# A change to a kernel

A Trainium2 kernel in Tile for eight cores. Each change is traced through the code before it is run; then its result is given, and at the end why.

## The inputs

From the reference program:

~~~python
kernel_name = 'mk_adj_resnorm_d1_adj_r2_6542ea'
_drawn_inputs = setup_float32
def setup_float32(seed: int=0):
    np.random.seed(seed)
    _w = jnp.asarray
    def _rec_inputs():
        import jax
        import jax.numpy as jnp
        _gk = jax.random.key(0)
        x = -8.776e-05 + 1 * jax.random.normal(jax.random.fold_in(_gk, 1), (10000, 128), jnp.float32)
        _a = jax.random.bernoulli(jax.random.fold_in(_gk, 2), 0.0002, (10000, 10000))
        _a = jnp.logical_or(_a, jnp.eye(10000, dtype=bool))
        _af = _a.astype(jnp.float32)
        _af = _af * jax.random.uniform(jax.random.fold_in(_gk, 3), (10000, 10000), jnp.float32, 0.05, 1)
        adj = _af
        return (x, adj)
    x, adj = _rec_inputs()
    def _L0_gnn_setup():
        import jax, jax.numpy as jnp
        import numpy as np
        N_USER = 10000
        N_ITEM = 10000
        HID = 128
        key = jax.random.key(0)
        k1, k2, k3, k4, k5, k6, k7 = jax.random.split(key, 7)
        scale = 1.0 / np.sqrt(HID)
        return {'user_feat': jax.random.normal(k1, (N_USER, HID), dtype=jnp.float32), 'item_feat': jax.random.normal(k2, (N_ITEM, HID), dtype=jnp.float32), 'adj': jax.random.uniform(k3, (N_USER, N_ITEM), dtype=jnp.float32), 'W_item': jax.random.uniform(k4, (HID, HID), dtype=jnp.float32, minval=-scale, maxval=scale), 'b_item': jax.random.uniform(k5, (HID,), dtype=jnp.float32, minval=-scale, maxval=scale), 'W_user': jax.random.uniform(k6, (HID, HID), dtype=jnp.float32, minval=-scale, maxval=scale), 'b_user': jax.random.uniform(k7, (HID,), dtype=jnp.float32, minval=-scale, maxval=scale)}
    _L0_gnn_all = _L0_gnn_setup()
    _L0_gnn_in = {k: v for k, v in _L0_gnn_all.items() if k in ('item_feat', 'W_item', 'b_item', 'W_user', 'b_user')}
    del _L0_gnn_all
    return {'x': x, 'adj': adj, 'L0_gnn_item_feat': _L0_gnn_in['item_feat'], 'L0_gnn_W_item': _L0_gnn_in['W_item'], 'L0_gnn_b_item': _L0_gnn_in['b_item'], 'L0_gnn_W_user': _L0_gnn_in['W_user'], 'L0_gnn_b_user': _L0_gnn_in['b_user']}
def setup_float32(seed=0):
    import zlib
    import numpy as np
    out = dict(_drawn_inputs(seed))
    spreads = {}
    factors = {}
    for name, (base, spread) in spreads.items():
        noise = np.random.default_rng([zlib.crc32(name.encode()), seed]).standard_normal(out[name].shape)
        drawn = base * np.exp(spread * noise) if base else spread * noise
        out[name] = jnp.asarray(drawn.astype(out[name].dtype))
    for name, factor in factors.items():
        out[name] = (out[name] * factor).astype(out[name].dtype)
    return out
def setup_inputs():
    return {k: jnp.asarray(v).astype(jnp.bfloat16) for k, v in setup_float32(0).items()}
~~~

## The kernel

This version passes the check below.

~~~python
import concourse.bass as bass
import concourse.tile as tile
from concourse import mybir
from concourse.masks import make_identity
from concourse.replica_groups import get_cc_xor_peer_info
BF = mybir.dt.bfloat16
F32 = mybir.dt.float32
U32 = mybir.dt.uint32
ALU = mybir.AluOpType
ACTF = mybir.ActivationFunctionType
ENG = mybir.EngineType
NC = 10
PW = 127
P0 = 1000 - 7 * PW
NQ = 1250
NB = 20
JF = NQ // 64
W = NB * 64
EPS = 1e-5
PIECES = [(0, 3), (3, 6), (6, 8), (8, 10)]
SWAPS = [(0, 2), (2, 4), (4, 6), (6, 8), (8, 10)]
ORDER = [(t[0], int(t[1])) for t in "s0 s1 s2 o0 s3 o1 s4 o2 s5 o3 s6 o4 s7 o5 s8 o6 s9 o7 o8 o9".split()]
GROUPS = {0: [("s", 0, 4)], 2: [("o", 0, 4)], 5: [("s", 4, 8)], 10: [("o", 4, 8)], 13: [("s", 8, 10)]}
LATE = ("o", 8, 10)
CUTS = {18: (0, 10, 20), 19: (0, 10, 20)}
def input_shard_spec():
    return {"adj": (None, "hbm"), "L0_gnn_item_feat": ("hbm", None)}
def kernel(tc, ins, outs):
    nc = tc.nc
    item = ins["L0_gnn_item_feat"]
    adj = ins["adj"].rearrange("(P c) f -> P c f", c=NC)
    x = ins["x"].rearrange("(P c) d -> P (c d)", c=NC)
    out = outs[0].rearrange("(P c) d -> P c d", c=NC)
    with (
        tc.sbuf_pool(name="const", bufs=1) as cpool,
        tc.sbuf_pool(name="trp", bufs=4) as tpool,
        tc.sbuf_pool(name="work", bufs=2) as wpool,
        tc.psum_pool(name="acc", bufs=3) as accp,
        tc.psum_pool(name="pst", bufs=2) as pst,
    ):
        w_it = cpool.tile([128, 128], BF, name="w_it")
        w_us = cpool.tile([128, 128], BF, name="w_us")
        b_it = cpool.tile([128, 128], BF, name="b_it")
        b_row = cpool.tile([1, 128], BF, name="b_row")
        b_us = cpool.tile([1, 128], BF, name="b_us")
        ring = cpool.tile([128, 8, 3 * W], BF, name="ring")
        bbuf = {t: [cpool.tile([128, 4, W], BF, name=f"bbuf_{t}{i}") for i in range(2)] for t in "so"}
        it = ring[:, 6:8, :].rearrange("p k f -> p (k f)")[:, 0 : NB * 256].rearrange("p (j d) -> p j d", d=256)
        nc.vector.memset(it[:, JF, :], 0.0)
        nc.vector.memset(bbuf["s"][0][:].bitcast(U32), 0)
        nc.scalar.dma_start(out=w_it[:], in_=ins["L0_gnn_W_item"][:, :])
        for j0, j1 in ((0, 8), (8, JF)):
            for q in range(4):
                src = item[q * NQ + 64 * j0 : q * NQ + 64 * j1, :].rearrange("(j c b) d -> c j (b d)", c=32, b=2)
                nc.sync.dma_start(out=it[32 * q : 32 * q + 32, j0:j1, :], in_=src)
        rest = (NQ - 64 * JF) // 2
        for q in range(4):
            src = item[q * NQ + 64 * JF : (q + 1) * NQ, :].rearrange("(c b) d -> c (b d)", b=2)
            nc.gpsimd.dma_start(out=it[32 * q : 32 * q + rest, JF, :], in_=src)
        nc.gpsimd.dma_start(out=b_row[:], in_=ins["L0_gnn_b_item"].rearrange("(o d) -> o d", o=1))
        pid = nc.partition_id()
        place_o = (pid + 7) % 8
        place_s = (pid + 8 - (pid % 2) * 2) % 8
        base = {"o": place_o * PW, "s": place_s * PW}
        high = {"o": (place_o % 7) * PW + P0, "s": (place_s % 7) * PW + P0}
        full = {"o": pid != 0, "s": pid != 1}
        is0 = pid == 0
        ident = cpool.tile([128, 128], BF, name="ident")
        make_identity(nc, ident[:])
        ones = cpool.tile([1, 128], BF, name="ones")
        nc.gpsimd.memset(ones[:], 1.0)
        eps = cpool.tile([128, 1], F32, name="eps")
        nc.gpsimd.memset(eps[:], EPS)
        xs = cpool.tile([128, NC, 128], BF, name="xs")
        nc.gpsimd.memset(xs[96:128, :, :], 0.0)
        xf = xs[:].rearrange("p c d -> p (c d)")
        nc.gpsimd.dma_start(out=w_us[:], in_=ins["L0_gnn_W_user"][:, :])
        nc.gpsimd.dma_start(out=b_us[:], in_=ins["L0_gnn_b_user"].rearrange("(o d) -> o d", o=1))
        nc.gpsimd.dma_start(out=xf[0:P0, :], in_=x[bass.ds(base["o"], P0), :])
        nc.gpsimd.dma_start(out=xf[P0:PW, :], in_=x[bass.ds(high["o"], PW - P0), :], cond=full["o"])
        def cuts(k):
            c = CUTS.get(k, (0, NB))
            return list(zip(c, c[1:]))
        def place(k, j0, j1):
            return ring[:, k % 8, 192 * j0 : 192 * j1].rearrange("p (g f) -> p g f", g=3)
        for k in range(6):
            nc.gpsimd.memset(place(k, 0, NB)[:, :, NQ:], 0.0)
        for t, i in (("o", 0), ("s", 1), ("o", 1)):
            nc.gpsimd.memset(bbuf[t][i][:].bitcast(U32), 0)
        where = {}
        def load_b(t, c0, c1, eng=nc.sync, after=None):
            i = sum(1 for key in where if key[0] == t and key[1] in starts[t]) % 2
            for c in range(c0, c1):
                where[t, c] = bbuf[t][i][:, c - c0, :]
            for q in range(4):
                for r0, r1, b, kw in ((0, P0 - 96, base[t] + 96, {}), (P0 - 96, PW - 96, high[t], {"cond": full[t]})):
                    d = eng.dma_start(out=bbuf[t][i][32 * q + r0 : 32 * q + r1, 0 : c1 - c0, 0:NQ],
                                      in_=adj[bass.ds(b, r1 - r0), c0:c1, q * NQ : (q + 1) * NQ], **kw)
                    if after is not None:
                        tc.add_manual_dep(d.ins, after.ins.name,
                                          mybir.DependencyInfo(mybir.DependencyClass.Sync, mybir.DependencyReason.DATA),
                                          reason="not before its time")
        starts = {t: {c0 for g in [*GROUPS.values(), [LATE]] for u, c0, _ in g if u == t} for t in "so"}
        def load(k):
            if k >= len(ORDER):
                return
            for g in GROUPS.get(k, ()):
                load_b(*g)
            t, c = ORDER[k]
            for j0, j1 in cuts(k):
                dst = place(k, j0, j1)
                f0, f1 = 64 * j0, min(64 * j1, NQ)
                if j0 and j1 == NB:
                    nc.gpsimd.memset(dst[:, :, f1 - f0 :], 0.0)
                for q in range(4):
                    src = adj[bass.ds(base[t], 96), c, q * NQ + f0 : q * NQ + f1].rearrange("(g r) f -> r g f", r=32)
                    nc.sync.dma_start(out=dst[32 * q : 32 * q + 32, :, 0 : f1 - f0], in_=src)
        def transpose_to(dst, srcs):
            ps = pst.tile([128, 1024], BF, name="ps_t")
            for i, s in enumerate(srcs):
                nc.tensor.transpose(ps[:, 128 * i : 128 * i + 128], s, ident[:])
            nc.scalar.copy(dst, ps[:, : 128 * len(srcs)])
        wT = cpool.tile([128, 256], BF, name="wT")
        h = cpool.tile([128, 2 * NB, 128], BF, name="h")
        xT = cpool.tile([128, NC, 128], BF, name="xT")
        res = cpool.tile([128, NC, 128], BF, name="res")
        mine = cpool.tile([128, NC, 128], BF, name="mine")
        theirs = cpool.tile([128, NC, 128], BF, name="theirs")
        every = cpool.tile([128, 7, NC, 128], BF, name="every")
        with tc.collective(replica_groups=[list(range(8))], shared_outs=[theirs[:], every[:]],
                           sems=len(SWAPS) + len(PIECES)) as cc:
            itv = it.rearrange("p j (b d) -> p (j b) d", b=2)
            def make_h():
                transpose_to(wT[:, 0:128], [w_it[:]])
                ps = pst.tile([128, 512], F32, name="ps_h")
                nc.tensor.matmul(ps[:, 0:128], ones[:], b_row[:], start=True, stop=True)
                nc.scalar.copy(b_it[:], ps[:, 0:128])
                held = []
                for k in range(0, 2 * NB + 8, 8):
                    if k < 2 * NB:
                        itT = wpool.tile([128, 1024], BF, name="itT")
                        transpose_to(itT[:], [itv[:, k + i, :] for i in range(8)])
                        held.append((k, itT))
                    if k == 0:
                        continue
                    k0, it0 = held.pop(0)
                    for m in range(0, 8, 4):
                        ps = pst.tile([128, 512], F32, name="ps_h")
                        for i in range(4):
                            nc.tensor.matmul(ps[:, 128 * i : 128 * (i + 1)], it0[:, 128 * (m + i) : 128 * (m + i + 1)],
                                             wT[:, 0:128], start=True, stop=True)
                        nc.vector.tensor_tensor(h[:, k0 + m : k0 + m + 4, :], ps[:].rearrange("p (a d) -> p a d", d=128),
                                                b_it[:].unsqueeze(1).to_broadcast([128, 4, 128]), op=ALU.add)
                for k in (6, 7):
                    nc.gpsimd.memset(place(k, 0, NB)[:, :, NQ:], 0.0)
            def make_xT():
                transpose_to(wT[:, 128:256], [w_us[:]])
                for c0, c1 in ((0, 5), (5, 10)):
                    transpose_to(xT[:, c0:c1, :].rearrange("p a d -> p (a d)"), [xs[:, c, :] for c in range(c0, c1)])
            hv = h[:].rearrange("p (j b) d -> p j b d", b=2)
            def swap(si):
                c0, c1 = SWAPS[si]
                sem = cc.sems[si]
                for arm in tc.SwitchCoreId([ENG.Pool], n=128):
                    peer = get_cc_xor_peer_info(arm.logical, 1)
                    cc.remote_dma(theirs[:, c0:c1, :], mine[:, c0:c1, :], remote_sem=sem,
                                  pid=peer.peer_pid, routing_id=peer.peer_routing_id,
                                  dma_engine_mask=peer.peer_dma_mask)
                    cc.wait_inc(sem, bin(peer.peer_dma_mask).count("1"), acquire=[theirs[:, c0:c1, :]])
            def send(pi):
                c0, c1 = PIECES[pi]
                sem = cc.sems[len(SWAPS) + pi]
                for arm in tc.SwitchCoreId([ENG.Pool], n=128):
                    rank = arm.logical % 8
                    if rank:
                        peer = get_cc_xor_peer_info(arm.logical, rank)
                        cc.remote_dma(every[:, rank - 1, c0:c1, :], res[:, c0:c1, :], remote_sem=sem,
                                      pid=peer.peer_pid, routing_id=peer.peer_routing_id,
                                      dma_engine_mask=peer.peer_dma_mask)
                    else:
                        got = sum(bin(get_cc_xor_peer_info(arm.logical + r, r).peer_dma_mask).count("1")
                                  for r in range(1, 8))
                        cc.wait_inc(sem, got, acquire=[every[:, :, c0:c1, :]])
            def store(pi):
                c0, c1 = PIECES[pi]
                last = pi == len(PIECES) - 1
                nc.sync.dma_start(out=out[0 : 7 * PW, c0:c1, :].rearrange("(r p) c d -> p r (c d)", p=PW),
                                  in_=every[0:PW, :, c0:c1, :].rearrange("p r c d -> p r (c d)"), cond=is0)
                (nc.scalar if last else nc.sync).dma_start(out=out[7 * PW : 1000, c0:c1, :], in_=res[0:P0, c0:c1, :], cond=is0)
            def finish_steps(ci, acc):
                last = ci == NC - 1
                y = wpool.tile([128, 128], F32, name="y")
                st = wpool.tile([128, 6], F32, name="st")
                mv = wpool.tile([128, 2], F32, name="mv")
                rstd = wpool.tile([128, 2], F32, name="rstd")
                yield nc.vector.scalar_tensor_tensor(y[:], acc[:, 0:128], 0.0, xs[:, ci, :], op0=ALU.max, op1=ALU.add)
                yield nc.vector.bn_stats(st[:], y[:])
                nc.vector.bn_aggr(mv[:], st[:])
                nc.scalar.activation(rstd[:, 0:1], mv[:, 1:2], ACTF.Sqrt, bias=eps[:], scale=1.0)
                yield mv
                nc.vector.reciprocal(rstd[:, 0:1], rstd[:, 0:1])
                if last:
                    nc.vector.tensor_scalar(res[:, ci, :], y[:], mv[:, 0:1], rstd[:, 0:1],
                                            op0=ALU.subtract, op1=ALU.mult)
                else:
                    nc.vector.scalar_tensor_tensor(rstd[:, 1:2], mv[:, 0:1], -1.0, rstd[:, 0:1],
                                                   op0=ALU.mult, op1=ALU.mult)
                    nc.scalar.activation(res[:, ci, :], y[:], ACTF.Identity, bias=rstd[:, 1:2], scale=rstd[:, 0:1])
                for pi, (_, c1) in enumerate(PIECES):
                    if c1 == ci + 1:
                        send(pi)
                        stores.append([pi, 3])
            lns, stores = [], []
            def ln(i=len(ORDER) * 2, late=False):
                if lns and (lns[0][1] < i or lns[0][1] == i and late) and next(lns[0][0], None) is None:
                    lns.pop(0)
            parts = [(k, j0, j1) for k in range(len(ORDER)) for j0, j1 in cuts(k)]
            ts = []
            def flip_b(i):
                lead = 1 if parts[i][0] < 18 <= parts[min(i + 2, len(parts) - 1)][0] else 2
                while len(ts) < min(i + 1 + lead, len(parts)):
                    k, j0, j1 = parts[len(ts)]
                    t = tpool.tile([128, NB, 4, 32], U32, name="t")
                    ts.append(t)
                    a = where[ORDER[k]][:, 64 * j0 : 64 * j1].bitcast(U32)
                    nc.vector.transpose(t[:, 0 : j1 - j0, 3, :], a.rearrange("p (j c) -> p j c", c=32))
            def flip_a(t, k, j0, j1):
                return nc.vector.transpose(t[:, 0 : j1 - j0, 0:3, :].rearrange("p j g r -> p g j r"),
                                    place(k, j0, j1).bitcast(U32).rearrange("p g (j c) -> p g j c", c=32))
            with tc.manual_schedule(engines={ENG.DVE, ENG.PE, ENG.SP}):
                make_h()
                load(0)
                load(1)
                flip_b(-1)
                for i, (k, j0, j1) in enumerate(parts):
                    kind, c = ORDER[k]
                    if j0 == 0:
                        load(k + 2)
                        if k == 2:
                            make_xT()
                        acc = accp.tile([128, 512], F32, name="acc")
                        if kind == "o":
                            nc.tensor.matmul(acc[:, 0:128], ones[:], b_us[:], start=True, stop=False)
                            nc.tensor.matmul(acc[:, 0:128], xT[:, c, :], wT[:, 128:256], start=False, stop=False)
                    for e in stores:
                        e[1] -= 1
                    while stores and stores[0][1] < 0:
                        store(stores.pop(0)[0])
                    if kind == "o" and j1 == NB:
                        nc.tensor.matmul(acc[:, 0:128], ident[:], theirs[:, c, :], start=False, stop=False)
                    t = ts[i]
                    done = flip_a(t, k, j0, j1)
                    if k == 13:
                        load_b(*LATE, eng=nc.gpsimd, after=done)
                    if i < len(parts) - 1:
                        ln(i)
                    flip_b(i)
                    if i < len(parts) - 1:
                        ln(i, True)
                    tv = t[:].rearrange("p j g r -> p j (g r)").bitcast(BF).rearrange("p j (u b) -> p j u b", b=2)
                    for j in range(j0, j1):
                        for b in range(2):
                            nc.tensor.matmul(acc[:, 0:128], tv[:, j - j0, :, b], hv[:, j, b, :],
                                             start=(kind == "s" and j == 0 and b == 0), stop=(j == NB - 1 and b == 1))
                    if j1 == NB and kind == "o":
                        lns.append((finish_steps(c, acc), i + 1))
                    elif j1 == NB:
                        nc.scalar.copy(mine[:, c, :], acc[:, 0:128])
                        for si, (_, c1) in enumerate(SWAPS):
                            if c1 == c + 1:
                                swap(si)
                while lns:
                    ln()
                for pi, _ in stores:
                    store(pi)
~~~

## The check

Each version is built for the chip and then run in the instruction-level simulator with its race detector on. The run must end, and the outputs must be finite and agree with the reference within bounds. A version can fail by a data race, a semaphore race, a deadlock, NaN or inf, wrong values, a read of memory that it has not written, or a refusal by the build. The simulator fills memory that was never written with NaN and refuses most reads of bytes that still belong to an earlier tile. Tile gives a tile its slot at its first write; tiles of one tag take their slots in the order in which the code first writes them, while other ready work may be reordered; a deadlock over slots is found when the kernel is built.

## Change 1, to the kernel above

~~~diff
--- before.py
+++ after.py
@@ -14,15 +14,17 @@
 P0 = 1000 - 7 * PW
 NQ = 1250
 NB = 20
-JF = NQ // 64
+JH = NB // 2
 W = NB * 64
+LEFT = NQ - 32 * 2 * JH
+VALID = [(0, JH, 32), (JH, JH + LEFT % (2 * JH) // 2, LEFT // (2 * JH) + 1), (JH + LEFT % (2 * JH) // 2, NB, LEFT // (2 * JH))]
 EPS = 1e-5
 PIECES = [(0, 3), (3, 6), (6, 8), (8, 10)]
-SWAPS = [(0, 2), (2, 4), (4, 6), (6, 8), (8, 10)]
-ORDER = [(t[0], int(t[1])) for t in "s0 s1 s2 o0 s3 o1 s4 o2 s5 o3 s6 o4 s7 o5 s8 o6 s9 o7 o8 o9".split()]
-GROUPS = {0: [("s", 0, 4)], 2: [("o", 0, 4)], 5: [("s", 4, 8)], 10: [("o", 4, 8)], 13: [("s", 8, 10)]}
-LATE = ("o", 8, 10)
-CUTS = {18: (0, 10, 20), 19: (0, 10, 20)}
+SWAPS = [(0, 2), (2, 4), (4, 6), (6, 8), (9, 10), (8, 9)]
+ORDER = [(t[0], int(t[1])) for t in "s0 s1 s2 o0 s3 o1 s4 o2 s5 o3 s6 o4 s7 o5 s9 o6 s8 o9 o7 o8".split()]
+GROUPS = {0: [("s", 0, 4)], 2: [("o", 0, 4)], 5: [("s", 5, 9)], 10: [("o", 5, 9)]}
+ON_PE = (4, 9)
+CUTS = {18: (0, JH, NB), 19: (0, JH, NB)}
 def input_shard_spec():
     return {"adj": (None, "hbm"), "L0_gnn_item_feat": ("hbm", None)}
 def kernel(tc, ins, outs):
@@ -36,27 +38,32 @@
         tc.sbuf_pool(name="trp", bufs=4) as tpool,
         tc.sbuf_pool(name="work", bufs=2) as wpool,
         tc.psum_pool(name="acc", bufs=3) as accp,
-        tc.psum_pool(name="pst", bufs=2) as pst,
+        tc.psum_pool(name="pst", bufs=3) as pst,
+        tc.psum_pool(name="psh", bufs=2) as psh,
     ):
         w_it = cpool.tile([128, 128], BF, name="w_it")
         w_us = cpool.tile([128, 128], BF, name="w_us")
         b_it = cpool.tile([128, 128], BF, name="b_it")
+        b_part = [cpool.tile([128, 128], BF, name=f"b_part{i}") for i in range(2)]
+        mask = cpool.tile([128, 2], F32, name="mask")
         b_row = cpool.tile([1, 128], BF, name="b_row")
         b_us = cpool.tile([1, 128], BF, name="b_us")
         ring = cpool.tile([128, 8, 3 * W], BF, name="ring")
         bbuf = {t: [cpool.tile([128, 4, W], BF, name=f"bbuf_{t}{i}") for i in range(2)] for t in "so"}
         it = ring[:, 6:8, :].rearrange("p k f -> p (k f)")[:, 0 : NB * 256].rearrange("p (j d) -> p j d", d=256)
-        nc.vector.memset(it[:, JF, :], 0.0)
+        nc.vector.memset(it[:, JH:NB, :].bitcast(U32), 0)
         nc.vector.memset(bbuf["s"][0][:].bitcast(U32), 0)
         nc.scalar.dma_start(out=w_it[:], in_=ins["L0_gnn_W_item"][:, :])
-        for j0, j1 in ((0, 8), (8, JF)):
+        for i, nc_ in ((0, 32), (1, LEFT // (2 * JH))):
             for q in range(4):
-                src = item[q * NQ + 64 * j0 : q * NQ + 64 * j1, :].rearrange("(j c b) d -> c j (b d)", c=32, b=2)
-                nc.sync.dma_start(out=it[32 * q : 32 * q + 32, j0:j1, :], in_=src)
-        rest = (NQ - 64 * JF) // 2
+                i0 = q * NQ + i * 64 * JH
+                src = item[i0 : i0 + nc_ * 2 * JH, :].rearrange("(c i) d -> c (i d)", c=nc_)
+                nc.sync.dma_start(out=it[32 * q : 32 * q + nc_, JH * i : JH * (i + 1), :].rearrange("p j f -> p (j f)"), in_=src)
+        rest = LEFT % (2 * JH)
         for q in range(4):
-            src = item[q * NQ + 64 * JF : (q + 1) * NQ, :].rearrange("(c b) d -> c (b d)", b=2)
-            nc.gpsimd.dma_start(out=it[32 * q : 32 * q + rest, JF, :], in_=src)
+            src = item[(q + 1) * NQ - rest : (q + 1) * NQ, :].rearrange("(o i) d -> o (i d)", o=1)
+            p = 32 * q + LEFT // (2 * JH)
+            nc.gpsimd.dma_start(out=it[p : p + 1, JH : JH + rest // 2, :].rearrange("p j f -> p (j f)"), in_=src)
         nc.gpsimd.dma_start(out=b_row[:], in_=ins["L0_gnn_b_item"].rearrange("(o d) -> o d", o=1))
         pid = nc.partition_id()
         place_o = (pid + 7) % 8
@@ -88,30 +95,35 @@
         for t, i in (("o", 0), ("s", 1), ("o", 1)):
             nc.gpsimd.memset(bbuf[t][i][:].bitcast(U32), 0)
         where = {}
-        def load_b(t, c0, c1, eng=nc.sync, after=None):
+        def load_b(t, c0, c1):
             i = sum(1 for key in where if key[0] == t and key[1] in starts[t]) % 2
             for c in range(c0, c1):
                 where[t, c] = bbuf[t][i][:, c - c0, :]
             for q in range(4):
                 for r0, r1, b, kw in ((0, P0 - 96, base[t] + 96, {}), (P0 - 96, PW - 96, high[t], {"cond": full[t]})):
-                    d = eng.dma_start(out=bbuf[t][i][32 * q + r0 : 32 * q + r1, 0 : c1 - c0, 0:NQ],
+                    nc.sync.dma_start(out=bbuf[t][i][32 * q + r0 : 32 * q + r1, 0 : c1 - c0, 0:NQ],
                                       in_=adj[bass.ds(b, r1 - r0), c0:c1, q * NQ : (q + 1) * NQ], **kw)
-                    if after is not None:
-                        tc.add_manual_dep(d.ins, after.ins.name,
-                                          mybir.DependencyInfo(mybir.DependencyClass.Sync, mybir.DependencyReason.DATA),
-                                          reason="not before its time")
-        starts = {t: {c0 for g in [*GROUPS.values(), [LATE]] for u, c0, _ in g if u == t} for t in "so"}
+        def rows(t):
+            return bbuf[t][0][:].rearrange("p k f -> p (k f)").rearrange("p (h q f) -> p h q f", h=2, q=4)
+        def load_rows(t, c):
+            for i in range(2):
+                f0, f1 = 64 * JH * i, min(64 * JH * (i + 1), NQ)
+                for r0, r1, b, kw in ((0, P0, base[t], {}), (P0, PW, high[t], {"cond": full[t]})):
+                    src = adj[bass.ds(b, r1 - r0), c, :].rearrange("p (q f) -> p q f", q=4)[:, :, f0:f1]
+                    nc.sync.dma_start(out=rows(t)[r0:r1, i, :, 0 : f1 - f0], in_=src, **kw)
+        starts = {t: {c0 for g in GROUPS.values() for u, c0, _ in g if u == t} for t in "so"}
         def load(k):
             if k >= len(ORDER):
                 return
             for g in GROUPS.get(k, ()):
                 load_b(*g)
             t, c = ORDER[k]
+            if c in ON_PE:
+                load_rows(t, c)
+                return
             for j0, j1 in cuts(k):
                 dst = place(k, j0, j1)
                 f0, f1 = 64 * j0, min(64 * j1, NQ)
-                if j0 and j1 == NB:
-                    nc.gpsimd.memset(dst[:, :, f1 - f0 :], 0.0)
                 for q in range(4):
                     src = adj[bass.ds(base[t], 96), c, q * NQ + f0 : q * NQ + f1].rearrange("(g r) f -> r g f", r=32)
                     nc.sync.dma_start(out=dst[32 * q : 32 * q + 32, :, 0 : f1 - f0], in_=src)
@@ -132,27 +144,35 @@
             itv = it.rearrange("p j (b d) -> p (j b) d", b=2)
             def make_h():
                 transpose_to(wT[:, 0:128], [w_it[:]])
-                ps = pst.tile([128, 512], F32, name="ps_h")
+                ps = psh.tile([128, 512], F32, name="ps_h")
                 nc.tensor.matmul(ps[:, 0:128], ones[:], b_row[:], start=True, stop=True)
                 nc.scalar.copy(b_it[:], ps[:, 0:128])
+                biases = [b_it]
+                for m, (_, _, n) in enumerate(VALID[1:]):
+                    nc.vector.tensor_reduce(mask[:, m : m + 1], ident[:].rearrange("p (q c) -> p q c", c=32)[:, :, 0:n],
+                                            axis=mybir.AxisListType.XY, op=ALU.add)
+                    nc.vector.tensor_scalar(b_part[m][:], b_it[:], mask[:, m : m + 1], None, op0=ALU.mult)
+                    biases.append(b_part[m])
                 held = []
                 for k in range(0, 2 * NB + 8, 8):
                     if k < 2 * NB:
-                        itT = wpool.tile([128, 1024], BF, name="itT")
+                        itT = wpool.tile([128, 1024], BF, name="itT", bufs=3)
                         transpose_to(itT[:], [itv[:, k + i, :] for i in range(8)])
                         held.append((k, itT))
                     if k == 0:
                         continue
                     k0, it0 = held.pop(0)
                     for m in range(0, 8, 4):
-                        ps = pst.tile([128, 512], F32, name="ps_h")
+                        ps = psh.tile([128, 512], F32, name="ps_h")
                         for i in range(4):
                             nc.tensor.matmul(ps[:, 128 * i : 128 * (i + 1)], it0[:, 128 * (m + i) : 128 * (m + i + 1)],
                                              wT[:, 0:128], start=True, stop=True)
-                        nc.vector.tensor_tensor(h[:, k0 + m : k0 + m + 4, :], ps[:].rearrange("p (a d) -> p a d", d=128),
-                                                b_it[:].unsqueeze(1).to_broadcast([128, 4, 128]), op=ALU.add)
-                for k in (6, 7):
-                    nc.gpsimd.memset(place(k, 0, NB)[:, :, NQ:], 0.0)
+                        pv = ps[:].rearrange("p (a d) -> p a d", d=128)
+                        for (v0, v1, _), bias in zip(VALID, biases):
+                            a0, a1 = max(2 * v0, k0 + m), min(2 * v1, k0 + m + 4)
+                            if a0 < a1:
+                                nc.vector.tensor_tensor(h[:, a0:a1, :], pv[:, a0 - k0 - m : a1 - k0 - m, :],
+                                                        bias[:].unsqueeze(1).to_broadcast([128, a1 - a0, 128]), op=ALU.add)
             def make_xT():
                 transpose_to(wT[:, 128:256], [w_us[:]])
                 for c0, c1 in ((0, 5), (5, 10)):
@@ -188,7 +208,7 @@
                                   in_=every[0:PW, :, c0:c1, :].rearrange("p r c d -> p r (c d)"), cond=is0)
                 (nc.scalar if last else nc.sync).dma_start(out=out[7 * PW : 1000, c0:c1, :], in_=res[0:P0, c0:c1, :], cond=is0)
             def finish_steps(ci, acc):
-                last = ci == NC - 1
+                last = ci == ORDER[-1][1]
                 y = wpool.tile([128, 128], F32, name="y")
                 st = wpool.tile([128, 6], F32, name="st")
                 mv = wpool.tile([128, 2], F32, name="mv")
@@ -206,11 +226,14 @@
                     nc.vector.scalar_tensor_tensor(rstd[:, 1:2], mv[:, 0:1], -1.0, rstd[:, 0:1],
                                                    op0=ALU.mult, op1=ALU.mult)
                     nc.scalar.activation(res[:, ci, :], y[:], ACTF.Identity, bias=rstd[:, 1:2], scale=rstd[:, 0:1])
-                for pi, (_, c1) in enumerate(PIECES):
-                    if c1 == ci + 1:
-                        send(pi)
-                        stores.append([pi, 3])
+                for pi in whole(PIECES, "done", ci):
+                    send(pi)
+                    stores.append([pi, 3])
             lns, stores = [], []
+            ready = {"done": set(), "s": set()}
+            def whole(groups, kind, c):
+                ready[kind].add(c)
+                return [i for i, (c0, c1) in enumerate(groups) if c0 <= c < c1 and ready[kind] >= set(range(c0, c1))]
             def ln(i=len(ORDER) * 2, late=False):
                 if lns and (lns[0][1] < i or lns[0][1] == i and late) and next(lns[0][0], None) is None:
                     lns.pop(0)
@@ -220,13 +243,17 @@
                 lead = 1 if parts[i][0] < 18 <= parts[min(i + 2, len(parts) - 1)][0] else 2
                 while len(ts) < min(i + 1 + lead, len(parts)):
                     k, j0, j1 = parts[len(ts)]
+                    if ORDER[k][1] in ON_PE:
+                        ts.append(None)
+                        continue
                     t = tpool.tile([128, NB, 4, 32], U32, name="t")
                     ts.append(t)
                     a = where[ORDER[k]][:, 64 * j0 : 64 * j1].bitcast(U32)
-                    nc.vector.transpose(t[:, 0 : j1 - j0, 3, :], a.rearrange("p (j c) -> p j c", c=32))
+                    nc.vector.transpose(t[:, 0 : j1 - j0, 3, :].rearrange("p (h j) r -> p h j r", j=JH),
+                                        a.rearrange("p (h c j) -> p h j c", c=32, j=JH))
             def flip_a(t, k, j0, j1):
-                return nc.vector.transpose(t[:, 0 : j1 - j0, 0:3, :].rearrange("p j g r -> p g j r"),
-                                    place(k, j0, j1).bitcast(U32).rearrange("p g (j c) -> p g j c", c=32))
+                return nc.vector.transpose(t[:, 0 : j1 - j0, 0:3, :].rearrange("p (h j) g r -> p g h j r", j=JH),
+                                           place(k, j0, j1).bitcast(U32).rearrange("p g (h c j) -> p g h j c", c=32, j=JH))
             with tc.manual_schedule(engines={ENG.DVE, ENG.PE, ENG.SP}):
                 make_h()
                 load(0)
@@ -249,26 +276,39 @@
                     if kind == "o" and j1 == NB:
                         nc.tensor.matmul(acc[:, 0:128], ident[:], theirs[:, c, :], start=False, stop=False)
                     t = ts[i]
-                    done = flip_a(t, k, j0, j1)
-                    if k == 13:
-                        load_b(*LATE, eng=nc.gpsimd, after=done)
+                    if t is not None:
+                        flip_a(t, k, j0, j1)
                     if i < len(parts) - 1:
                         ln(i)
                     flip_b(i)
                     if i < len(parts) - 1:
                         ln(i, True)
-                    tv = t[:].rearrange("p j g r -> p j (g r)").bitcast(BF).rearrange("p j (u b) -> p j u b", b=2)
-                    for j in range(j0, j1):
-                        for b in range(2):
-                            nc.tensor.matmul(acc[:, 0:128], tv[:, j - j0, :, b], hv[:, j, b, :],
-                                             start=(kind == "s" and j == 0 and b == 0), stop=(j == NB - 1 and b == 1))
+                    blocks = [(j, b) for j in range(j0, j1) for b in range(2)]
+                    def multiply(lhsT, j, b):
+                        nc.tensor.matmul(acc[:, 0:128], lhsT, hv[:, j, b, :], start=(kind == "s" and j == 0 and b == 0),
+                                         stop=(j == NB - 1 and b == 1))
+                    if t is not None:
+                        tv = t[:].rearrange("p j g r -> p j (g r)").bitcast(BF).rearrange("p j (u b) -> p j u b", b=2)
+                        for j, b in blocks:
+                            multiply(tv[:, j - j0, :, b], j, b)
+                    else:
+                        rv = rows(kind).rearrange("p h q (c j b) -> p h j b (q c)", c=32, b=2)
+                        held = []
+                        for g in range(0, len(blocks) + 16, 8):
+                            if g < len(blocks):
+                                itT = wpool.tile([128, 1024], BF, name="itT", bufs=3)
+                                transpose_to(itT[:], [rv[:, j // JH, j % JH, b] for j, b in blocks[g : g + 8]])
+                                held.append(itT)
+                            if g >= 16:
+                                itT = held.pop(0)
+                                for m, (j, b) in enumerate(blocks[g - 16 : g - 8]):
+                                    multiply(itT[:, 128 * m : 128 * m + 128], j, b)
                     if j1 == NB and kind == "o":
                         lns.append((finish_steps(c, acc), i + 1))
                     elif j1 == NB:
                         nc.scalar.copy(mine[:, c, :], acc[:, 0:128])
-                        for si, (_, c1) in enumerate(SWAPS):
-                            if c1 == c + 1:
-                                swap(si)
+                        for si in whole(SWAPS, "s", c):
+                            swap(si)
                 while lns:
                     ln()
                 for pi, _ in stores:
~~~

### Trace

1. The diff in order.
- Constants: `JF` becomes `JH = 10`; `LEFT` and `VALID` are new; `SWAPS` gets six entries; `ORDER` moves columns 8 and 9; `GROUPS` loses columns 4 and 9, which go to `ON_PE`; `LATE` goes.
- Pools: `pst` bufs 3, new `psh` bufs 2. New tiles `b_part` and `mask`.
- Item load: a memset of `it[:, JH:NB, :]`, new DMAs in contiguous item order.
- `load_b` loses `eng` and `after`; `rows` and `load_rows` reuse `bbuf[t][0]`; `load` loses a pad memset.
- `make_h`: masked biases, `itT` bufs 3; the memset of pads of ring slots 6 and 7 is removed.
- `whole` replaces the end-of-group test for swaps and sends.
- `flip_a`, `flip_b`: order (h c j). The loop gains a TensorE transpose path.

2. Item layout. LEFT = 1250 − 640 = 610; 610 // 20 = 30, 610 % 20 = 10. VALID = (0,10,32), (10,15,31), (15,20,30). Half 0: partition 32q+c, items 20c to 20c+19. Half 1: 30 full partitions, then partition 32q+30 gets 10 items in j 10..14. The rest of half 1 is zero from the memset, which all later DMAs overlap and so follow. Each `mask` column sums identity columns with c < n, giving 1 or 0. So h is exactly 0 for c = 31 at j ≥ 10 and for c = 30 at j ≥ 15. `ident` is built before `make_h` reads it. Padding positions in the adjacency operand therefore meet a zero h, so their contents need only be finite.

3. Space. PSUM: acc 3 + ps_t 3 + ps_h 2 = 8 banks of 2 KiB, exactly full; `ps_t` is 1024 bf16 = 2 KiB, one bank. SBUF grows by about 3 KiB on a total near 195 KB, under about 208 KiB.

4. Does `rows` clobber live data? `rows(t)` covers 2·4·640 = 5120 elements of `bbuf[t][0]`. ORDER places s4 at k=6, o4 at 11, s9 at 14, o9 at 17. `load(6)` is written at k=4; `flip_b(3)` has already flipped indices 0..5, including s3 at 4. `load(11)` comes at k=9; `flip_b(8)` reached index 10, past o3 at 9. s9 reloads at k=12 after s4 was used at 6; o9 at k=15 after o4 at 11. The group (5,9) takes i = 1, the other buffer. Tile keeps the write after the earlier reads.

5. Are the pads of `rows` finite? `load_rows` writes f 0..639 in half 0 and 0..609 in half 1. Positions 610..639 of half 1 hold old columns or zeros, all from a memset plus loads. Rows 111..126 on the core whose `full` is false hold older finite values and give only unused users. Partition 127 is zero. Those meet finite numbers only.

6. New PE path. `rv[:, h, j, b]` has q step 640 and c step 20, and 32·20 = 640, so (q c) folds into one step of 20; 128 columns. In the loop g = 0, 8, 16 writes three `itT` tiles before the first pop, and bufs is 3; the tile at g = 24 needs the first's slot, whose multiplies were issued at g = 16. g = 48 pops blocks 32..39. No slot cycle appears.

7. Swaps and sends. s9 at k=14 completes (9,10), index 4; s8 at 16 completes (8,9), index 5; sems = 6 + 4. `theirs` column 9 is read at k=17, column 8 at k=19. PIECES (8,10) completes at o8, the last, and `last` follows `ORDER[-1][1] = 8`. `whole` is bound before any generator runs.

8. The removed memset in `load` for the cut parts. k=18 uses slot 2, second half, elements 1920..3839 seen as three runs of 640; pads are at 2530..2559, 3170..3199 and 3810..3839. The first and last are pads of the full layout, zeroed by `for k in range(6)`. The middle is in the g=2 run of k=10's load, finite. Slot 3 for k=19 is alike, with k=11 on PE and k=3 as the earlier loader. Both are finite and meet h = 0.

9. The removed memset of slots 6 and 7. Who writes those pads now? The surviving loop is `for k in range(6)`, slots 0..5. Slot 6 would serve k=6 and k=14, which are s4 and s9, both on PE, so it is not read by `flip_a`. Slot 7 serves k=7 (o2) and k=15 (o6), both ordinary columns.

`it` is the first 20·256 = 5120 elements of the 7680 in slots 6 and 7. Slot 7 starts at flat 3840, so `it` covers only its offsets 0..1279. `load(7)` writes offsets 0..1249, 1280..2529 and 2560..3809. Pad 1250..1279 holds old item data, finite. Pads 2530..2559 (flat 6370 on) and 3810..3839 have no writer: not the `it` memset, not a DMA, not the removed memset. They are simulator fill, NaN.

10. Is that fill consumed? `flip_a` on k=7 reads `place(7, 0, 20)`, all 640 words of each g, as (h c j). Words 625..639 are half 1, c = 30 with j 5..9 and c = 31. They land in `t[:, 15:20, 1:3, :]` and, for c = 31, `t[:, 10:20, 1:3, :]`, on partitions 32q+30 and 32q+31. `multiply(tv[:, j - j0, :, b], j, b)` then feeds them to TensorE as bf16. h there is 0, but 0 × NaN is NaN, so users 32..95 of `acc` for o2 turn NaN from j = 10 on. The LayerNorm of o2 writes `res[:, 2, :]`, which belongs to PIECES (0,3), and goes to `out`. `ALU.max` with 0 might drop a NaN, but the matmul has already met it.

11. Weighing. The unwritten pads of slot 7 are certain on every core and every schedule, first met at o2. Its cause is a read of bytes no line writes; the transposes move it as U32 words, and it is first a floating-point value as NaN in the matmuls of o2. The other places closed. The forecast is that NaN appears on the way to the output, with an uninitialised-read report as the next likeliest form of the same fault.

Verdict before the run: it produces NaN or inf (chance of passing: 4 in 100).

### Result

The version read memory that it had not written, or went out of bounds.

~~~text
concourse.bass_interp.WorkerFailure: Worker process crashed during simulation: 1 (exit code 1), 2 (exit code 1), 3 (exit code 1), 4 (exit code 1), 5 (exit code 1), 6 (exit code 1), 7 (exit code 1)
Worker 1 raised RuntimeError: Attempt to read data for sbuf tensor ring_120 (id: 14) accessed memory that's partially uninitialized
(The other workers' errors are in this exception's `raised`, and on stderr.)
~~~

## Trying a fix

Steps 9 and 10 found this fault. The message's `ring_120` is the tensor `ring`: slot 7 has pads 2530..2559 and 3810..3839 that nothing writes. Runs g = 1 and 2 need zeros, early and clear of `it`.

~~~diff
--- before.py
+++ after.py
@@ -91,4 +91,5 @@
         def place(k, j0, j1):
             return ring[:, k % 8, 192 * j0 : 192 * j1].rearrange("p (g f) -> p g f", g=3)
+        nc.gpsimd.memset(place(7, 0, NB)[:, 1:3, NQ:], 0.0)
         for k in range(6):
             nc.gpsimd.memset(place(k, 0, NB)[:, :, NQ:], 0.0)
~~~

The new memset fills the two unwritten pads of slot 7, and later loads stop at `NQ`. It leaves run 0 alone, whose pad lies inside `it` and holds finite data that meets a zero h. Slot 6 is never flipped, and the cut parts find written bytes. No space or semaphore is added. What remains is a fault further on, in the TensorE path or the reordered swaps, that the stopped run never reached. Chance of passing: 86 in 100.

The patched version passed the check.

The run confirms the cause: one memset of two pads lets the version pass in the simulator; it was not run on a chip. It cures the fault. It takes back only part of the removed memset over slots 6 and 7, and the rest of the change stands. The cause's "need zeros" is too strong: finite contents suffice, since h is 0 there.

## Why change 1 failed

The rule comes from the check: a version can fail by a read of memory that it has not written, as `flip_a`'s read of these pads did here, whatever the value is later multiplied by. Before the change, `for k in (6, 7): nc.gpsimd.memset(place(k, 0, NB)[:, :, NQ:], 0.0)` at the end of `make_h` protected these lines. Run g = 0 needs no such write, because `it` covers its pad.

On a chip the pads would hold leftover bytes. They meet h = 0, so finite leftovers add nothing and a NaN or inf pattern would spoil o2. Not run.

The trace in hindsight. Steps 9 and 10 found the cause. The form of the failure was misjudged: step 11 says "The forecast is that NaN appears on the way to the output", and the run stopped with an uninitialised read, which step 11 put second. The check's own text states that an unwritten read fails, and the DVE transpose reads the pads before any matmul does.

Step 2 says of the memset of `it[:, JH:NB, :]` that "all later DMAs overlap" it: false. The four half-0 DMAs write j 0..9 and the memset covers j 10..19; of the item loads, only the half-1 and remainder DMAs overlap it.

Steps 4, 6 and 8, on the reuse of `bbuf`, the TensorE path and the cut parts, hold in the code, and the patched version, which adds only one memset, passed with those lines as they were.

To carry over. When a pad memset over reused buffer slots is removed, list for each slot which later reader takes in a pad and which write covers each pad that is read; an earlier aliasing view, such as `it`, may cover only part of the slot.
